# A change to a kernel

A Trainium2 kernel in raw Bass. Each change is traced through the code before it is run; then its result is given, and at the end why.

## The inputs

From the reference program:

~~~python
kernel_name = 'mk_adaln_ffn_d2_seqx_r8_da0e74'
~~~

The reference program's inputs, by name, type and shape:

~~~text
x: float32 [128, 32, 128]
fside_BxS_0: float32 [128, 32]
cond_1024: float32 [128, 128]
L0_ffn_gate_weight: float32 [8, 128]
L0_ffn_gate_bias: float32 [8]
L0_ffn_up_weights: float32 [8, 64, 128]
L0_ffn_down_weights: float32 [8, 128, 64]
L0_ffn_shared_up_weight: float32 [256, 128]
L0_ffn_shared_down_weight: float32 [128, 256]
L1_cond_Wz: float32 [256, 128]
L1_cond_bz: float32 [128]
L1_cond_Wr: float32 [256, 128]
L1_cond_br: float32 [128]
L1_cond_Wh: float32 [256, 128]
L1_cond_bh: float32 [128]
L1_cond_Wp: float32 [128, 128]
L1_cond_bp: float32 [128]
L1_ffn_ln1_w: float32 [128]
L1_ffn_ln1_b: float32 [128]
L1_ffn_w_qkv: float32 [128, 384]
L1_ffn_w_proj: float32 [128, 128]
L1_ffn_ln2_w: float32 [128]
L1_ffn_ln2_b: float32 [128]
L1_ffn_gate_w: float32 [128, 8]
L1_ffn_gate_b: float32 [8]
L1_ffn_w1: float32 [8, 128, 512]
L1_ffn_w2: float32 [8, 512, 128]
~~~

## The kernel

This version passes the check below. Parts that the changes do not touch are left out, as marked.

~~~python
import concourse.bass as bass
from concourse import mybir
from contextlib import ExitStack
F32 = mybir.dt.float32
BF16 = mybir.dt.bfloat16
I32 = mybir.dt.int32
ALU = mybir.AluOpType
ACT = mybir.ActivationFunctionType
AX = mybir.AxisListType
P = 128
B, N, D = 128, 32, 128
T = B * N
G = T // P
BG = P // N
MU, TOL, EPS, ITERS = 0.1, 1e-9, 1e-12, 31
HALF = G // 2
HB = HALF * BG
class Memory:
    def __init__(self, nc, ctx):
        self.nc, self.ctx = nc, ctx
    def sb(self, name, shape, dt=F32):
        return self.ctx.enter_context(self.nc.sbuf_tensor(name, shape, dt))
    def ps(self, name, shape, dt=F32):
        return self.ctx.enter_context(self.nc.psum_tensor(name, shape, dt))
    def sem(self, name):
        return self.ctx.enter_context(self.nc.semaphore(name))
class Chain:
    def __init__(self, eng, sem, start=0):
        self.eng, self.sem, self.n = eng, sem, start
    def step(self, ins):
        ins.then_inc(self.sem, 1)
        self.n = self.n + 1
        self.eng.wait_ge(self.sem, self.n)
def high_halves(t):
    return t[:].bitcast(BF16).rearrange("p k (m two) -> p k m two", two=2)[:, :, :, 1]
def constants(nc, mem, keep):
    ident = keep.sb("ident", [P, P])
# ... lines 38 to 42 left out
    ident_b = keep.sb("ident_b", [P, P], BF16)
    made = mem.sem("const_made")
    with nc.Block() as block:
        @block.gpsimd
        def _(pool):
# ... lines 48 to 57 left out
            for t, width in ((same_batch, N), (own_batch, 1)):
                v = t[:].rearrange("p (b n) -> p b n", n=width)
                c.step(g.memset(t[:], 1.0))
                c.step(g.affine_select(out=v, in_=v, compare_op=ALU.is_ge, fill=0.0, base=0,
                                       pattern=[[-N, BG], [0, width]], channel_multiplier=1))
                c.step(g.affine_select(out=v, in_=v, compare_op=ALU.is_ge, fill=0.0, base=N - 1,
                                       pattern=[[N, BG], [0, width]], channel_multiplier=-1))
    return ident, ident_b, same_batch, own_batch, ones, neg_tol, rounds
def sinkhorn(nc, io, consts, K, KT, u_last, v_last, early, x_n, zeros, sorted_x, cleared):
    ident, ident_b, same_batch, own_batch, ones, neg_tol, rounds = consts
    with ExitStack() as ctx:
        mem = Memory(nc, ctx)
# ... lines 70 to 85 left out
        still = mem.sb("still", [1, 2, ITERS])
# ... lines 87 to 98 left out
        Kv = K[:].rearrange("p (g m) -> p g m", m=D)
        KTv = KT[:].rearrange("p (b n) -> p b n", n=N)
        with nc.Block() as block:
            @block.sync
            def _(sp):
                sp.dma_start(KT[:], io["x_t"]).then_inc(s["xt_in"], 16)
                sp.dma_start(Kv, xv).then_inc(s["x_in"], 16)
                sp.dma_start(c_t[:], io["cond_t"]).then_inc(s["cr_in"], 16)
                sp.dma_start(r_t[:], io["r_t"]).then_inc(s["cr_in"], 16)
                sp.dma_start(early.wx[:], io["gru_wx"].rearrange("(g p) d -> p g d", p=P)).then_inc(early.gru_in, 16)
                sp.dma_start(early.wh[:], io["gru_wh"].rearrange("(g p) d -> p g d", p=P)).then_inc(early.gru_in, 16)
                sp.dma_start(early.wp[:], io["gru_wp"]).then_inc(early.gru_in, 16)
                sp.dma_start(early.bias[:], io["gru_b"]).then_inc(early.gru_in, 16)
                sp.dma_start(early.h_in[:], io["cond_t"]).then_inc(early.gru_in, 16)
# ... lines 113 to 124 stand in the diff
                nc.scalar.activation(KT[:], KT[:], ACT.Exp, scale=-1.0 / MU).then_inc(s["kt_exp"], 1)
                act.wait_ge(s["x_in"], 16)
                nc.scalar.activation(K[:], K[:], ACT.Exp, scale=-1.0 / MU).then_inc(s["k_exp"], 1)
                act.wait_ge(s["k_scaled"], 1)
                nc.scalar.copy(ktp[:, 0, :], KT[:]).then_inc(s["part1"], 1)
                act.wait_ge(s["k_scaled"], 2)
                nc.scalar.copy(kp[:, 0, :], K[:]).then_inc(s["part1"], 1)
            @block.tensor
            def _(pe):
                pe.wait_ge(s["ksum_ready"], 1)
                nc.tensor.matmul(ps_v[0][:, 0:B], ones[:], ktsum[:], start=True, stop=True).then_inc(s["sums_mm"], 1)
                pe.wait_ge(s["ksum_ready"], 2)
                nc.tensor.matmul(ps_v[1][:, 0:G], same_batch[:], ksum[:], start=True, stop=True).then_inc(s["sums_mm"], 1)
# ... lines 138 to 255 left out
        with nc.Block() as block:
            @block.tensor
            def _(pe):
                nc.tensor.matmul(ps_v[0][0:1, 0:ITERS], ones[:, 0:1], moved[:], start=True, stop=True).then_inc(s["overs"], 1)
            @block.vector
            def _(dve):
                v = nc.vector
                c = Chain(dve, s["kdone"])
                dve.wait_ge(s["overs"], 1)
                c.step(v.tensor_scalar(still[:, 0, :], ps_v[0][0:1, 0:ITERS], 0.0, float(2 * ITERS), ALU.is_gt, ALU.mult))
                c.step(v.tensor_tensor(still[:, 1, :], still[:, 0, :], rounds[:], ALU.add))
                c.step(v.tensor_reduce(stop[:], still[:, 1, :], AX.X, ALU.min))
                c.step(v.tensor_scalar(stop_i[:], stop[:], float(ITERS), None, ALU.min))
# ... lines 269 to 283 stand in the diff
        pair_lo = mem.sb("pair_lo", [P, 2 * G, 2])
        best = mem.sb("best", [P, 2 * G])
        second = mem.sb("second", [P, 2 * G])
        third = mem.sb("third", [P, 2 * G])
        gmask = mem.sb("gmask", [P, G, 2])
        eq = mem.sb("eq", [P, G, E])
# ... lines 290 to 509 stand in the diff
                            hidden(p)
                        else:
                            output(p)
                def from_x(t):
                    if t % STEPS == 0:
                        pe.wait_ge(y_read, t // STEPS + 1)
                    if t >= 1:
                        pe.wait_ge(z_done, t)
# ... lines 518 to 531 stand in the diff
                        h = h_in[:]
                    else:
                        pe.wait_ge(y_done, t)
# ... lines 535 to 603 stand in the diff
                            dve.wait_ge(h_done, q)
                        h = h_in[:]
                    else:
                        dve.wait_ge(y_done, t)
                        h = ys[:, t - 1, :]
                    tt(rh[:], gate[:, R, :], h, ALU.mult).then_inc(rh_done, 1)
                    dve.wait_ge(z_done, t + 1)
                    c.step(tt(zh[:], gate[:, Z, :], h, ALU.mult))
                    c.step(tt(kept[:], h, zh[:], ALU.subtract))
# ... lines 613 to 620 stand in the diff
        self.mean = mem.sb(name + "_mean", [P, N])
        self.var = mem.sb(name + "_var", [P, N])
        self.a = mem.sb(name + "_a", [P, N])
        self.root = mem.sb(name + "_root", [P, N])
        self.rstd = mem.sb(name + "_rstd", [P, N])
# ... lines 626 to 633 left out
        c.step(v.scalar_tensor_tensor(out=self.var[:], in0=self.var[:], scalar=1.0 / D, in1=self.a[:],
                                      op0=ALU.mult, op1=ALU.add))
# ... lines 636 to 642 left out
TC = 4
CHUNKS = N // TC
def norm_first(nc, io, consts, ys, y_nat, xn_t):
    ident = consts[0]
    with ExitStack() as ctx:
        mem = Memory(nc, ctx)
# ... lines 649 to 653 left out
        wb_in, y_mm, y_out, stats, own, rooted, xh_done, x_mm, x_out = (
            mem.sem("a_" + n) for n in ("wb_in", "y_mm", "y_out", "stats", "own", "rooted", "xh_done", "x_mm", "x_out"))
        with nc.Block() as block:
            @block.sync
            def _(sp):
                sp.dma_start(wb[:], io["ln1_wb"]).then_inc(wb_in, 16)
            @block.tensor
            def _(pe):
                for c in range(CHUNKS):
                    if c >= 2:
                        pe.wait_ge(y_out, c - 1)
                    for k in range(TC):
                        last = nc.tensor.transpose(ps_n[c % 2][:, k * D:(k + 1) * D], ys[:, c * TC + k, :], ident[:])
# ... lines 667 to 707 left out
def attention(nc, io, consts, xn_t, o_t):
    ident = consts[0]
    CB = 8
    NC = B // CB
    GR = CB // BG
    J, R, DK = 4, 4, 8
# ... lines 714 to 716 left out
        mem = Memory(nc, ctx)
# ... lines 718 to 731 left out
        ps_t = mem.ps("ps_pt", [P, J * P])
# ... lines 733 to 740 left out
            def _(sp):
                sp.dma_start(w_qkv[:].rearrange("p k d -> p (k d)"), io["w_qkv"]).then_inc(w_in, 16)
# ... lines 743 to 834 left out
                def output(c):
                    act.wait_ge(o_mm, c + 1)
                    nc.scalar.copy(o_t[:, :, bass.ds(c * CB, CB)].rearrange("p n b -> p b n"),
                                   ps_o[:, 0:CT].rearrange("p (b n) -> p b n", n=N)).then_inc(o_out, 1)
# ... lines 839 to 899 left out
E_MOE, HID = 8, 4 * D
TILES = T // P + E_MOE - 1
SLOTS = TILES * P
def project_and_route(nc, io, consts, o_t, x2, xh, slot_i, expert_i, ln2_wb):
    ident, ones = consts[0], consts[4]
    E = E_MOE
    with ExitStack() as ctx:
        mem = Memory(nc, ctx)
        st = NormStats(mem, "ln2")
        w_proj = mem.sb("w_proj", [P, D])
        gate_w = mem.sb("gate_w1", [P, E])
        gate_b = mem.sb("gate_b1", [P, E])
        prefer = mem.sb("prefer1", [P, E])
        before = mem.sb("before", [P, P])
# ... lines 914 to 916 left out
        logits = mem.sb("logits1", [P, N, E])
        top = mem.sb("top1", [P, N])
        eq = mem.sb("eq1", [P, N, E])
        hot = mem.sb("hot1", [P, N, E])
        count = mem.sb("count1", [P, E, N])
# ... lines 922 to 928 left out
        ps_p = [mem.ps(f"ps_pr{k}", [P, TC * D]) for k in range(2)]
        ps_x = [mem.ps(f"ps_xt{k}", [P, TC * B]) for k in range(2)]
        ps_l = mem.ps("ps_lg", [P, N, E])
        ps_r = mem.ps("ps_rank", [P, N, E])
        ps_c = mem.ps("ps_count", [P, N, E])
        names = ("w_in", "made", "p_mm", "x2_done", "stats", "own", "rooted", "xh_done", "x_mm", "xn_out", "l_mm",
                 "hot_done", "r_mm")
        w_in, made, p_mm, x2_done, stats, own, rooted, xh_done, x_mm, xn_out, l_mm, hot_done, r_mm = (
            mem.sem("r_" + n) for n in names)
        with nc.Block() as block:
            @block.sync
            def _(sp):
                sp.dma_start(w_proj[:], io["w_proj"]).then_inc(w_in, 16)
                sp.dma_start(gate_w[:], io["gate_w1"]).then_inc(w_in, 16)
                sp.dma_start(gate_b[:], io["gate_b1"].broadcast_to([P, E])).then_inc(w_in, 16)
                sp.dma_start(ln2_wb[:], io["ln2_wb"]).then_inc(w_in, 16)
# ... lines 945 to 987 left out
            def _(act):
                act.wait_ge(stats, 1)
                nc.scalar.activation(st.root[:], st.var[:], ACT.Sqrt).then_inc(rooted, 1)
                act.wait_ge(w_in, 64)
                for c in range(CHUNKS):
                    act.wait_ge(x_mm, c + 1)
                    if c >= 2:
                        act.wait_ge(l_mm, c - 1)
                    nc.scalar.activation(xn[:, c % 2, :], ps_x[c % 2][:], ACT.Identity, scale=ln2_wb[:, 0:1],
                                         bias=ln2_wb[:, 1:2]).then_inc(xn_out, 1)
# ... lines 998 to 1050 left out
def experts(nc, io, consts, x1, x2, xh, slot_i, expert_i, ln2_wb, w1, w2, w_ready, sorted_x, sorted_y, cleared):
    ident = consts[0]
    Q = HID // P
    LEAD = 3
    with ExitStack() as ctx:
        mem = Memory(nc, ctx)
# ... lines 1057 to 1062 left out
        ps_h = [mem.ps(f"m_h{k}", [P, HID]) for k in range(2)]
        ps_t = [mem.ps(f"m_t{k}", [P, HID]) for k in range(2)]
        ps_y = [mem.ps(f"m_y{k}", [P, 512]) for k in range(2)]
# ... lines 1066 to 1070 left out
        with nc.Block() as block:
# ... lines 1072 to 1168 left out
            def _(dve):
# ... lines 1170 to 1185 left out
                for c in range(CHUNKS):
                    here = x2[:, c * TC:(c + 1) * TC, :]
                    dve.wait_ge(r_mm, c + 1)
                    v.tensor_tensor(here, ps_h[c % 2][:].rearrange("p (t d) -> p t d", d=D), here, ALU.add).then_inc(r_out, 1)
                for c in range(CHUNKS):
                    here = x2[:, c * TC:(c + 1) * TC, :]
# ... lines 1192 to 1194 left out
                    v.tensor_tensor(here, here, xh[:, c * TC:(c + 1) * TC, :], ALU.add).then_inc(summed, 1)
        with nc.Block() as block:
            @block.sync
            def _(sp):
                for c in range(CHUNKS):
                    sp.dma_start(io["out"].rearrange("b t d -> b (t d)")[:, c * TC * D:(c + 1) * TC * D],
                                 x2[:, c * TC:(c + 1) * TC, :].rearrange("p t d -> p (t d)")).then_inc(out_done, 16)
                sp.wait_ge(out_done, 16 * CHUNKS)
def adaln_ffn(nc, io):
    with ExitStack() as ctx:
        keep = Memory(nc, ctx)
        buf_a = keep.sb("buf_a", [P, T])
        buf_b = keep.sb("buf_b", [P, T])
# ... lines 1208 to 1214 stand in the diff
        slot_i = keep.sb("slot_i", [P, N], I32)
        expert_i = keep.sb("expert_i", [P, TILES], I32)
        ln2_wb = keep.sb("ln2_wb", [P, 2])
        early = EarlyWeights(keep)
        sorted_x = nc.dram_tensor("sorted_x", (SLOTS, D), F32, kind="Internal").ap()
        sorted_y = nc.dram_tensor("sorted_y", (SLOTS, D), F32, kind="Internal").ap()
# ... lines 1221 to 1227 stand in the diff
        rows = buf_a[:].rearrange("p (t d) -> p t d", d=D)
# ... lines 1229 to 1235 stand in the diff
        experts(nc, io, consts, buf_x1, x2, rows, slot_i, expert_i, ln2_wb, w1, w2, w_ready, sorted_x, sorted_y, cleared)
def kernel(**inputs):
    import numpy as np
    import concourse.bacc as bacc
    from concourse.bass_utils import run_bass_kernel_spmd as run
# ... lines 1241 to 1243 left out
    wz, wr, wh = (a[f"L1_cond_W{k}"] for k in "zrh")
# ... lines 1245 to 1270 left out
    io = {k[3:]: nc.dram_tensor(k, v.shape, F32, kind="ExternalInput").ap() for k, v in laid.items()}
# ... lines 1272 to 1274 left out
~~~

## The check

Each version is built for the chip and then run in the instruction-level simulator with its race detector on. The run must end, and the outputs must be finite and agree with the reference within bounds. A version can fail by a data race, a semaphore race, a deadlock, NaN or inf, wrong values, a read of memory that it has not written, or a refusal by the build. The simulator fills memory that was never written with NaN and refuses most reads of bytes that still belong to an earlier tile.

## Change 1, to the kernel above

~~~diff
--- before.py
+++ after.py
@@ -113,12 +113,16 @@
                 sp.dma_start(early.up[:], io["up0_t"]).then_inc(early.ffn_in, 16)
                 sp.dma_start(early.down[:], io["down0_t"].rearrange("(j p) d -> p j d", p=P)).then_inc(early.ffn_in, 16)
                 sp.dma_start(x_n[:], io["x_nt"]).then_inc(early.ffn_in, 16)
+                sp.dma_start(early.gate_w[:], io["gate_w0_t"]).then_inc(early.gate_in, 16)
+                sp.dma_start(early.gate_b[:], io["gate_b0"].broadcast_to([P, 8])).then_inc(early.gate_in, 16)
                 sp.wait_ge(s["zeroed"], 1)
                 sp.dma_start(sorted_x.rearrange("(j p) d -> p j d", p=P),
                              zeros[:, None, :].broadcast_to([P, TILES, D])).then_inc(cleared, 16)
             @block.gpsimd
             def _(pool):
                 nc.gpsimd.memset(zeros[:], 0.0).then_inc(s["zeroed"], 1)
+                nc.gpsimd.iota(early.prefer[:], pattern=[[-1, 8]], base=8, channel_multiplier=0,
+                               allow_small_or_imprecise_dtypes=True).then_inc(early.pref, 1)
             @block.scalar
             def _(act):
                 act.wait_ge(s["xt_in"], 16)
@@ -269,15 +273,80 @@
                 k = v.value_load(stop_i[0:1, 0:1], min_val=0, max_val=ITERS)
                 c.step(v.tensor_reduce(u_last[:], u_hist[:, k + 1, :].rearrange("p (g b) -> p g b", b=BG), AX.X, ALU.add))
                 c.step(v.tensor_tensor(v_last[:], v_hist[:, k, :], c_t[:], ALU.mult))
-def plan_tokens(nc, io, consts, K, KT, u_last, v_last, cw_t, pt_n):
-    ident, ident_b = consts[0], consts[1]
+class EarlyWeights:
+    def __init__(self, mem):
+        self.wx = mem.sb("gru_wx", [P, 3, D])
+        self.wh = mem.sb("gru_wh", [P, 3, D])
+        self.wp = mem.sb("gru_wp", [P, D])
+        self.bias = mem.sb("gru_b", [P, 4])
+        self.h_in = mem.sb("h_in", [P, B])
+        self.up = mem.sb("up0", [P, 6 * P])
+        self.down = mem.sb("down0", [P, 6, D])
+        self.gate_w = mem.sb("gate_w0", [P, 8])
+        self.gate_b = mem.sb("gate_b0", [P, 8])
+        self.prefer = mem.sb("prefer0", [P, 8])
+        self.gru_in = mem.sem("gru_in")
+        self.ffn_in = mem.sem("ffn_in")
+        self.gate_in = mem.sem("gate_in")
+        self.pref = mem.sem("pref")
+class Schedule:
+    J, JR, STEPS = 6, 4, 4
+    ORDER = (4, 5, 0, 1, 2, 3)
+    QS = N // STEPS
+    PAIRS = QS * J
+    UPS_FIRST = 12
+    DOWNS_FIRST = 8
+    ACT_CAP = 3
+    RELUS = 3
+    def __init__(self):
+        ups = [("up", p) for p in range(self.UPS_FIRST, self.PAIRS)]
+        downs = [("down", p) for p in range(self.DOWNS_FIRST, self.PAIRS)]
+        left = []
+        for k in range(max(len(ups), len(downs))):
+            left += ups[k:k + 1] + downs[k:k + 1]
+        self.slots = [left[3 * t:3 * t + 3] for t in range(N)]
+        self.shared = [self.ORDER[p % self.J] >= self.JR for p in range(self.PAIRS)]
+        self.act_at = [[] for _ in range(N)]
+        self.gate_at = [[] for _ in range(N + 1)]
+        self.add_at = [[] for _ in range(N)]
+        waiting, carried = [], []
+        for t in range(N):
+            fresh = carried
+            carried = []
+            for k, (what, p) in enumerate(self.slots[t]):
+                if what == "up":
+                    (fresh if k == 0 else carried).append(p)
+                elif p % self.J == self.J - 1:
+                    self.add_at[t].append(p // self.J)
+            waiting += [("relu", p) for p in fresh] + [("square", p) for p in fresh if not self.shared[p]]
+            self.act_at[t], waiting = waiting[:self.ACT_CAP], waiting[self.ACT_CAP:]
+            self.gate_at[t + 1] = [p for what, p in self.act_at[t] if what == ("relu" if self.shared[p] else "square")]
+        assert not waiting and not carried
+        lead = list(range(self.UPS_FIRST))
+        late = [p for p in lead if not self.shared[p]]
+        self.relus = self.count([lead] + [[p for what, p in ops if what == "relu"] for ops in self.act_at])
+        self.squares = self.count([lead] + [[p for what, p in ops if what == "square"] for ops in self.act_at])
+        self.late = late[self.JR:self.JR + 2]
+        self.late_at = [late[self.JR + 2 + k:self.JR + 3 + k] for k in range(N)]
+        self.gates = self.count([late[:self.JR + 2]] + [x + y for x, y in zip(self.late_at, self.gate_at)])
+    def count(self, groups):
+        order = [p for group in groups for p in group]
+        return {p: k + 1 for k, p in enumerate(order)}
+def plan_ffn_gru(nc, io, consts, K, KT, u_last, v_last, pt_n, x_n, x1, ys, early, w1, w2, w_ready):
+    ident = consts[0]
     E, GE = 8, 4
     CH = 4
+    W = 512
+    CB = CH * BG
+    Z, R, C = range(3)
+    S = Schedule()
+    J, JR, STEPS, QS, PAIRS, ORDER = S.J, S.JR, S.STEPS, S.QS, S.PAIRS, S.ORDER
+    SLOTS_H = S.UPS_FIRST + 2
+    wx, wh, wp, bias, h_in, up, down = early.wx, early.wh, early.wp, early.bias, early.h_in, early.up, early.down
+    gate_w, gate_b, prefer = early.gate_w, early.gate_b, early.prefer
+    cw_d = nc.dram_tensor("cw_d", (E, T), F32, kind="Internal").ap()
     with ExitStack() as ctx:
         mem = Memory(nc, ctx)
-        gate_w = mem.sb("gate_w", [P, E])
-        gate_b = mem.sb("gate_b", [P, E])
-        prefer = mem.sb("prefer", [P, E])
         scores = mem.sb("scores", [P, G, E])
         biased = mem.sb("biased", [P, G, E])
         pair_hi = mem.sb("pair_hi", [P, 2 * G, 2])
@@ -290,220 +359,91 @@
         top = mem.sb("top", [P, G])
         hot = mem.sb("hot", [P, 2, G, E])
         cw = mem.sb("cw", [P, G, E])
-        cw_left = mem.sb("cw_left", [P, G, E])
-        cw_parts = mem.sb("cw_parts", [P, G, E, 3], BF16)
-        ps_t = [mem.ps(f"ps_t{h}", [P, 512]) for h in range(2)]
-        ps_l = mem.ps("ps_l", [P, G, E])
-        ps_c = [mem.ps(f"ps_c{h}", [3 * E, 1024], BF16) for h in range(2)]
-        gate_in, pref, scaled, t_mm, pt_ready, turned, l_mm, scored, dve_s, split, c_mm, c_copied = (
-            mem.sem(n) for n in ("gate_in", "pref", "scaled", "t_mm", "pt_ready", "pt_turned", "l_mm", "scored", "rt_dve", "split",
-                                 "c_mm", "c_copied"))
-        with nc.Block() as block:
-            @block.sync
-            def _(sp):
-                sp.dma_start(gate_w[:], io["gate_w0_t"]).then_inc(gate_in, 16)
-                sp.dma_start(gate_b[:], io["gate_b0"].broadcast_to([P, E])).then_inc(gate_in, 16)
-            @block.gpsimd
-            def _(pool):
-                nc.gpsimd.iota(prefer[:], pattern=[[-1, E]], base=E, channel_multiplier=0,
-                               allow_small_or_imprecise_dtypes=True).then_inc(pref, 1)
-            @block.tensor
-            def _(pe):
-                pe.wait_ge(gate_in, 32)
-                for c in range(G // CH):
-                    pe.wait_ge(scaled, c + 1)
-                    if c >= 2:
-                        pe.wait_ge(pt_ready, c - 1)
-                    for g in range(CH):
-                        gg = c * CH + g
-                        last = nc.tensor.transpose(ps_t[c % 2][:, g * P:(g + 1) * P], K[:, gg * P:(gg + 1) * P], ident[:])
-                    last.then_inc(t_mm, 1)
-                for c in range(G // CH):
-                    pe.wait_ge(pt_ready, c + 1)
-                    for gg in range(c * CH, (c + 1) * CH):
-                        last = nc.tensor.matmul(ps_l[:, gg, :], KT[:, gg * P:(gg + 1) * P], gate_w[:], start=True, stop=True)
-                last.then_inc(l_mm, 1)
-                pe.wait_ge(split, 1)
-                for c in range(G // 8):
-                    if c >= 2:
-                        pe.wait_ge(c_copied, c - 1)
-                    for g in range(8):
-                        last = nc.tensor.transpose(ps_c[c % 2][:, g * P:(g + 1) * P],
-                                                   cw_parts[:, c * 8 + g].rearrange("p e k -> p (e k)"), ident_b[:])
-                    last.then_inc(c_mm, 1)
-            @block.scalar
-            def _(act):
-                by_token = pt_n[:].rearrange("p (n b) -> p n b", b=B)
-                for c in range(G // CH):
-                    act.wait_ge(pt_ready, c + 1)
-                    nc.scalar.copy(by_token[:, :, c * CH * BG:(c + 1) * CH * BG].rearrange("p n b -> p b n"),
-                                   KT[:, c * CH * P:(c + 1) * CH * P].rearrange("p (b n) -> p b n", n=N)).then_inc(turned, 1)
-                act.wait_ge(l_mm, 1)
-                nc.scalar.activation(scores[:], ps_l[:], ACT.Sigmoid).then_inc(scored, 1)
-                cw_by_token = cw_t[:].rearrange("e (n b) -> e n b", b=B)
-                for c in range(G // 8):
-                    act.wait_ge(c_mm, c + 1)
-                    nc.scalar.copy(cw_by_token[:, :, c * 8 * BG:(c + 1) * 8 * BG].rearrange("e n b -> e b n"),
-                                   ps_c[c % 2][:].rearrange("e (b n) -> e b n", n=N)).then_inc(c_copied, 1)
-            @block.vector
-            def _(dve):
-                v = nc.vector
-                Kv = K[:].rearrange("p (g m) -> p g m", m=D)
-                W = CH * P
-                NB = CH * BG
-                for c in range(G // CH + 1):
-                    if c < G // CH:
-                        v.tensor_tensor(Kv[:, c * CH:(c + 1) * CH, :], Kv[:, c * CH:(c + 1) * CH, :],
-                                        u_last[:, c * CH:(c + 1) * CH, None].broadcast_to([P, CH, D]),
-                                        ALU.mult).then_inc(scaled, 1)
-                    if c >= 1:
-                        b = c - 1
-                        dve.wait_ge(t_mm, b + 1)
-                        v.tensor_tensor(KT[:, b * W:(b + 1) * W].rearrange("p (b n) -> p b n", n=N),
-                                        ps_t[b % 2][:].rearrange("p (b n) -> p b n", n=N),
-                                        v_last[:, b * NB:(b + 1) * NB, None].broadcast_to([P, NB, N]),
-                                        ALU.mult).then_inc(pt_ready, 1)
-                c = Chain(dve, dve_s)
-                dve.wait_ge(scored, 1)
-                dve.wait_ge(pref, 1)
-                dve.wait_ge(gate_in, 32)
-                c.step(v.tensor_tensor(biased[:], scores[:], gate_b[:, None, :].broadcast_to([P, G, E]), ALU.add))
-                quad = biased[:].rearrange("p g (q h w) -> p (g q) h w", q=2, w=2)
-                c.step(v.tensor_tensor(pair_hi[:], quad[:, :, :, 0], quad[:, :, :, 1], ALU.max))
-                c.step(v.tensor_tensor(pair_lo[:], quad[:, :, :, 0], quad[:, :, :, 1], ALU.min))
-                c.step(v.tensor_tensor(best[:], pair_hi[:, :, 0], pair_hi[:, :, 1], ALU.max))
-                c.step(v.tensor_tensor(second[:], pair_hi[:, :, 0], pair_hi[:, :, 1], ALU.min))
-                c.step(v.tensor_tensor(third[:], pair_lo[:, :, 0], pair_lo[:, :, 1], ALU.max))
-                c.step(v.tensor_tensor(second[:], second[:], third[:], ALU.max))
-                c.step(v.tensor_tensor(best[:], best[:], second[:], ALU.add))
-                gs = best[:].rearrange("p (g q) -> p g q", q=2)
-                c.step(v.tensor_tensor(gmask[:, :, 0], gs[:, :, 0], gs[:, :, 1], ALU.is_ge))
-                c.step(v.tensor_tensor(gmask[:, :, 1], gs[:, :, 0], gs[:, :, 1], ALU.is_lt))
-                c.step(v.tensor_tensor(biased[:].rearrange("p g (q w) -> p (g q) w", q=2),
-                                       biased[:].rearrange("p g (q w) -> p (g q) w", q=2),
-                                       gmask[:].rearrange("p g q -> p (g q)")[:, :, None].broadcast_to([P, 2 * G, GE]), ALU.mult))
-                for n in range(2):
-                    c.step(v.tensor_reduce(top[:], biased[:], AX.X, ALU.max))
-                    c.step(v.tensor_tensor(eq[:], biased[:], top[:, :, None].broadcast_to([P, G, E]), ALU.is_equal))
-                    c.step(v.tensor_tensor(eq[:], eq[:], prefer[:, None, :].broadcast_to([P, G, E]), ALU.mult))
-                    c.step(v.tensor_reduce(top[:], eq[:], AX.X, ALU.max))
-                    c.step(v.tensor_tensor(hot[:, n], eq[:], top[:, :, None].broadcast_to([P, G, E]), ALU.is_equal))
-                    if n == 0:
-                        c.step(v.scalar_tensor_tensor(out=biased[:], in0=hot[:, 0], scalar=-1e30, in1=biased[:],
-                                                      op0=ALU.mult, op1=ALU.add))
-                c.step(v.tensor_tensor(hot[:, 0], hot[:, 0], hot[:, 1], ALU.add))
-                c.step(v.tensor_tensor(cw[:], hot[:, 0], scores[:], ALU.mult))
-                c.step(v.tensor_reduce(top[:], cw[:], AX.X, ALU.add))
-                c.step(v.tensor_scalar(top[:], top[:], 1e-20, None, ALU.add))
-                c.step(v.reciprocal(top[:], top[:]))
-                c.step(v.tensor_tensor(cw[:], cw[:], top[:, :, None].broadcast_to([P, G, E]), ALU.mult))
-                c.step(v.tensor_scalar(cw[:], cw[:], 2.5, None, ALU.mult))
-                c.step(v.tensor_copy(cw_parts[:, :, :, 0], cw[:]))
-                c.step(v.tensor_tensor(cw_left[:], cw[:], cw_parts[:, :, :, 0], ALU.subtract))
-                c.step(v.tensor_copy(cw_parts[:, :, :, 1], cw_left[:]))
-                v.tensor_tensor(cw_parts[:, :, :, 2], cw_left[:], cw_parts[:, :, :, 1], ALU.subtract).then_inc(split, 1)
-class EarlyWeights:
-    def __init__(self, mem):
-        self.wx = mem.sb("gru_wx", [P, 3, D])
-        self.wh = mem.sb("gru_wh", [P, 3, D])
-        self.wp = mem.sb("gru_wp", [P, D])
-        self.bias = mem.sb("gru_b", [P, 4])
-        self.h_in = mem.sb("h_in", [P, B])
-        self.up = mem.sb("up0", [P, 6 * P])
-        self.down = mem.sb("down0", [P, 6, D])
-        self.gru_in = mem.sem("gru_in")
-        self.ffn_in = mem.sem("ffn_in")
-def ffn_and_gru(nc, io, pt_n, x_n, cw_t, x1, ys, early, w1, w2, w_ready):
-    J, JR, W = 6, 4, 512
-    STEPS = 4
-    QS = N // STEPS
-    PAIRS = QS * J
-    AHEAD = J + 2
-    LAG = 2
-    Z, R, C = range(3)
-    wx, wh, wp, bias, h_in, up, down = early.wx, early.wh, early.wp, early.bias, early.h_in, early.up, early.down
-    with ExitStack() as ctx:
-        mem = Memory(nc, ctx)
-        spread = mem.sb("spread", [24, JR, 2, 64], BF16)
-        relu = mem.sb("relu", [P, 3, W])
-        rc = mem.sb("rc", [P, 2, W])
-        gated = mem.sb("gated", [P, 3, W])
+        relu = mem.sb("relu", [P, S.RELUS, W])
+        act2 = mem.sb("act2", [P, SLOTS_H, W])
+        cw_b = mem.sb("cw_b", [P, 2, JR, W])
         gate = mem.sb("gate", [P, 3, B])
         rh = mem.sb("rh", [P, B])
         zh = mem.sb("zh", [P, B])
         kept = mem.sb("kept", [P, B])
         fresh = mem.sb("fresh", [P, B])
-        ps_h = [mem.ps(f"ps_h{h}", [P, W]) for h in range(2)]
-        ps_cw = mem.ps("ps_cw", [P, W])
-        ps_y = mem.ps("ps_y", [P, W])
+        ps_h = [mem.ps(f"ps_h{k}", [P, W]) for k in range(2)]
+        ps_y = [mem.ps(f"ps_y{k}", [P, W]) for k in range(2)]
         ps_r = mem.ps("ps_gr", [P, 512])
         ps_z = mem.ps("ps_gz", [P, 512])
         ps_c = [mem.ps(f"ps_gc{k}", [P, 512]) for k in range(2)]
         ps_p = ps_c[1]
-        made, h_mm, cw_mm, y_mm, h_read, cw_read, g_ready, y_read = (
-            mem.sem("f_" + n) for n in ("made", "h_mm", "cw_mm", "y_mm", "h_read", "cw_read", "g_ready", "y_read"))
+        ps_t = ps_c
+        ps_l = ps_r[:, 0:G * E].rearrange("p (g e) -> p g e", e=E)
+        ps_w = (ps_z, ps_c[0], ps_c[1])
+        cw_t = K[0:E, :]
+        cw_nb = cw_t.rearrange("e (n b) -> e n b", b=B)
+        pt_nb = pt_n[:].rearrange("p (n b) -> p n b", b=B)
+        scaled, t_mm, pt_ready, turned, l_mm, scored, dve_s, weighed, w_mm, w_even, w_odd, w_out, w_back0, w_back1 = (
+            mem.sem("p_" + n) for n in ("scaled", "t_mm", "pt_ready", "turned", "l_mm", "scored", "dve", "weighed", "w_mm",
+                                        "w_even", "w_odd", "w_out", "w_back0", "w_back1"))
+        w_back = (w_back0, w_back1)
+        h_mm, y_mm, relu_done, squared, gated, y_read = (
+            mem.sem("f_" + n) for n in ("h_mm", "y_mm", "relu_done", "squared", "gated", "y_read"))
         gates_mm, c_mm, p_mm, r_done, z_done, c_done, h_done, rh_done, y_done, own = (
             mem.sem("g_" + n) for n in ("gates_mm", "c_mm", "p_mm", "r_done", "z_done", "c_done", "h_done", "rh_done",
                                         "y_done", "own"))
-        def in_step(t):
-            first = (t // STEPS) * J + AHEAD
-            slots = []
-            for n in range(3 * (t % STEPS), 3 * (t % STEPS) + 3):
-                p = first + n // 2
-                if n % 2 == 0:
-                    slots.append(("up", p + LAG))
-                else:
-                    slots.append(("down", p))
-            real = [x if x[1] < PAIRS else None for x in slots]
-            return [x for x in real[:1] if x], [x for x in real[1:] if x]
-        lead = [("up", p) for p in range(LAG)]
-        for p in range(AHEAD):
-            lead += [("up", p + LAG), ("down", p)]
         with nc.Block() as block:
             @block.sync
             def _(sp):
-                sp.dma_start(w1[:], io["w1"]).then_inc(w_ready, 16)
-                sp.dma_start(w2[:], io["w2"]).then_inc(w_ready, 16)
-            @block.gpsimd
-            def _(pool):
-                g = nc.gpsimd
-                c = Chain(pool, made)
-                c.step(g.memset(spread[:], 1.0))
-                c.step(g.affine_select(out=spread[:], in_=spread[:], compare_op=ALU.is_ge, fill=0.0, base=0,
-                                       pattern=[[-6, JR], [-3, 2], [0, 64]], channel_multiplier=1))
-                c.step(g.affine_select(out=spread[:], in_=spread[:], compare_op=ALU.is_ge, fill=0.0, base=2,
-                                       pattern=[[6, JR], [3, 2], [0, 64]], channel_multiplier=-1))
-                for p in range(PAIRS):
-                    q, j = divmod(p, J)
-                    pool.wait_ge(h_read, p + 1)
-                    if p >= 3:
-                        pool.wait_ge(y_mm, p - 2)
-                    other = relu[:, p % 3, :]
-                    if j < JR:
-                        pool.wait_ge(cw_read, q * JR + j + 1)
-                        other = rc[:, j % 2, :]
-                    g.tensor_tensor(gated[:, p % 3, :], relu[:, p % 3, :], other, ALU.mult).then_inc(g_ready, 1)
+                sp.wait_ge(w_even, G // CH // 2)
+                sp.wait_ge(w_odd, G // CH // 2)
+                sp.dma_start(cw_d[:, 0:2 * W], cw_t[:, 0:2 * W]).then_inc(w_out, 16)
+                sp.dma_start(cw_d[:, 2 * W:T], cw_t[:, 2 * W:T]).then_inc(w_out, 16)
+                for q in range(QS):
+                    tok = slice(q * W, (q + 1) * W)
+                    sp.wait_ge(w_out, 32)
+                    if q >= 2:
+                        sp.wait_ge(gated, S.gates[(q - 1) * J - 1])
+                    for half in range(2):
+                        sp.dma_start(cw_b[half * 64:half * 64 + 64, q % 2],
+                                     cw_d[:, tok].rearrange("(j h) w -> h j w", h=2)[half][None].broadcast_to([64, JR, W])
+                                     ).then_inc(w_back[q % 2], 16)
+                    if q == 1:
+                        sp.dma_start(w1[:], io["w1"]).then_inc(w_ready, 16)
+                        sp.dma_start(w2[:], io["w2"]).then_inc(w_ready, 16)
             @block.tensor
             def _(pe):
                 mm = nc.tensor.matmul
+                def turn_plan(c):
+                    pe.wait_ge(scaled, c + 1)
+                    if c >= 2:
+                        pe.wait_ge(pt_ready, c - 1)
+                    for gg in range(c * CH, (c + 1) * CH):
+                        last = nc.tensor.transpose(ps_t[c % 2][:, (gg - c * CH) * P:(gg - c * CH + 1) * P],
+                                                   K[:, gg * P:(gg + 1) * P], ident[:])
+                    last.then_inc(t_mm, 1)
+                def logits(c):
+                    pe.wait_ge(pt_ready, c + 1)
+                    for gg in range(c * CH, (c + 1) * CH):
+                        last = mm(ps_l[:, gg, :], KT[:, gg * P:(gg + 1) * P], gate_w[:], start=True, stop=True)
+                    last.then_inc(l_mm, 1)
+                def turn_weights(c):
+                    if c >= 3:
+                        pe.wait_ge(w_odd if c % 2 == 0 else w_even, (c - 3) // 2 + 1)
+                    for g in range(CH):
+                        last = nc.tensor.transpose(ps_w[c % 3][0:E, g * P:(g + 1) * P], cw[:, c * CH + g, :], ident[:])
+                    last.then_inc(w_mm, 1)
                 def hidden(p):
-                    q, j = divmod(p, J)
-                    tok = slice(q * W, (q + 1) * W)
+                    q, k = divmod(p, J)
+                    j = ORDER[k]
                     if p >= 2:
-                        pe.wait_ge(h_read, p - 1)
-                    mm(ps_h[p % 2][:], up[:, j * P:(j + 1) * P], pt_n[:, tok], start=True, stop=True).then_inc(h_mm, 1)
-                    if j < JR:
-                        r = q * JR + j
-                        if r >= 1:
-                            pe.wait_ge(cw_read, r)
-                        mm(ps_cw[:], spread[:, j].rearrange("p a b -> p (a b)"), cw_t[:, tok],
-                           start=True, stop=True).then_inc(cw_mm, 1)
+                        pe.wait_ge(relu_done, S.relus[p - 2])
+                    mm(ps_h[p % 2][:], up[:, j * P:(j + 1) * P], pt_n[:, q * W:(q + 1) * W], start=True, stop=True).then_inc(h_mm, 1)
                 def output(p):
-                    q, j = divmod(p, J)
-                    if j == 0 and q >= 1:
-                        pe.wait_ge(y_read, q)
-                    pe.wait_ge(g_ready, p + 1)
-                    mm(ps_y[:], down[:, j, :], gated[:, p % 3, :], start=j == 0, stop=j == J - 1).then_inc(y_mm, 1)
+                    q, k = divmod(p, J)
+                    if k == 0 and q >= 2:
+                        pe.wait_ge(y_read, q - 1)
+                    if p < S.UPS_FIRST and S.shared[p]:
+                        pe.wait_ge(squared, S.squares[p])
+                    else:
+                        pe.wait_ge(gated, S.gates[p])
+                    mm(ps_y[q % 2][:], down[:, ORDER[k], :], act2[:, p % SLOTS_H, :], start=k == 0, stop=k == J - 1).then_inc(y_mm, 1)
                 def ffn(slots):
                     for what, p in slots:
                         if what == "up":
@@ -518,14 +458,29 @@
                     mm(ps_r[:, 0:B], wx[:, R, :], x1[:, t, :], start=True, stop=False)
                     mm(ps_z[:, 0:B], wx[:, Z, :], x1[:, t, :], start=True, stop=False)
                     mm(ps_c[t % 2][:, 0:B], wx[:, C, :], x1[:, t, :], start=True, stop=False)
+                pe.wait_ge(early.gate_in, 32)
+                for c in range(G // CH):
+                    turn_plan(c)
+                    if c >= 1:
+                        logits(c - 1)
+                logits(G // CH - 1)
                 pe.wait_ge(early.ffn_in, 48)
-                pe.wait_ge(made, 3)
-                ffn(lead)
+                pe.wait_ge(turned, G // CH)
+                for p in range(S.UPS_FIRST):
+                    hidden(p)
+                for p in (0, 1):
+                    output(p)
+                pe.wait_ge(weighed, 1)
+                pe.wait_ge(scored, 1)
+                for c in range(G // CH):
+                    turn_weights(c)
+                for p in range(2, S.DOWNS_FIRST):
+                    output(p)
                 pe.wait_ge(early.gru_in, 80)
                 from_x(0)
                 for t in range(N):
                     q, k = divmod(t, STEPS)
-                    before, after = in_step(t)
+                    slots = S.slots[t]
                     if k == 0:
                         if q >= 1:
                             pe.wait_ge(h_done, q)
@@ -535,69 +490,150 @@
                         h = ys[:, t - 1, :]
                     mm(ps_r[:, 0:B], wh[:, R, :], h, start=False, stop=True).then_inc(gates_mm, 1)
                     mm(ps_z[:, 0:B], wh[:, Z, :], h, start=False, stop=True).then_inc(gates_mm, 1)
-                    ffn(before)
+                    ffn(slots[:1])
                     pe.wait_ge(rh_done, t + 1)
                     mm(ps_c[t % 2][:, 0:B], wh[:, C, :], rh[:], start=False, stop=True).then_inc(c_mm, 1)
                     if t + 1 < N:
                         from_x(t + 1)
-                    if k < STEPS - 1:
-                        ffn(after)
-                    else:
-                        ffn(after[:1])
-                        if q < QS - 1:
-                            pe.wait_ge(y_done, t + 1)
-                            mm(ps_p[:, 0:B], wp[:], ys[:, t, :], start=True, stop=True).then_inc(p_mm, 1)
-                        ffn(after[1:])
+                    ffn(slots[1:2])
+                    if k == STEPS - 1 and q < QS - 1:
+                        pe.wait_ge(y_done, t + 1)
+                        mm(ps_p[:, 0:B], wp[:], ys[:, t, :], start=True, stop=True).then_inc(p_mm, 1)
+                    ffn(slots[2:])
             @block.scalar
             def _(act):
                 fn = nc.scalar.activation
-                def ffn(slots):
-                    for what, p in slots:
-                        if what == "up":
-                            act.wait_ge(h_mm, p + 1)
-                            if p >= 3:
-                                act.wait_ge(g_ready, p - 2)
-                            fn(relu[:, p % 3, :], ps_h[p % 2][:], ACT.Relu).then_inc(h_read, 1)
-                ffn(lead)
+                def rectify(p):
+                    act.wait_ge(h_mm, p + 1)
+                    if p >= S.RELUS:
+                        before = p - S.RELUS
+                        if before in S.squares:
+                            act.wait_ge(squared, S.squares[before])
+                        else:
+                            act.wait_ge(gated, S.gates[before])
+                    fn(relu[:, p % S.RELUS, :], ps_h[p % 2][:], ACT.Relu).then_inc(relu_done, 1)
+                def square(p):
+                    act.wait_ge(relu_done, S.relus[p])
+                    if p >= SLOTS_H:
+                        act.wait_ge(y_mm, p - SLOTS_H + 1)
+                    fn(act2[:, p % SLOTS_H, :], relu[:, p % S.RELUS, :], ACT.Square).then_inc(squared, 1)
+                def ffn(ops):
+                    for what, p in ops:
+                        if what == "relu":
+                            rectify(p)
+                        else:
+                            square(p)
+                for c in range(G // CH):
+                    act.wait_ge(pt_ready, c + 1)
+                    nc.scalar.copy(pt_nb[:, :, c * CB:(c + 1) * CB].rearrange("p n b -> p b n"),
+                                   KT[:, c * CH * P:(c + 1) * CH * P].rearrange("p (b n) -> p b n", n=N)).then_inc(turned, 1)
+                act.wait_ge(l_mm, G // CH)
+                fn(scores[:], ps_l, ACT.Sigmoid).then_inc(scored, 1)
+                for p in range(S.UPS_FIRST):
+                    rectify(p)
+                    square(p)
+                for c in range(0, G // CH, 2):
+                    act.wait_ge(w_mm, c + 1)
+                    nc.scalar.copy(cw_nb[:, :, c * CB:(c + 1) * CB],
+                                   ps_w[c % 3][0:E, :].rearrange("e (b n) -> e n b", n=N)).then_inc(w_even, 1)
                 act.wait_ge(early.gru_in, 80)
                 for t in range(N):
                     q, k = divmod(t, STEPS)
-                    before, after = in_step(t)
                     act.wait_ge(gates_mm, t * 2 + 1)
                     fn(gate[:, R, :], ps_r[:, 0:B], ACT.Sigmoid, bias=bias[:, R:R + 1]).then_inc(r_done, 1)
                     act.wait_ge(gates_mm, t * 2 + 2)
                     fn(gate[:, Z, :], ps_z[:, 0:B], ACT.Sigmoid, bias=bias[:, Z:Z + 1]).then_inc(z_done, 1)
-                    ffn(before)
                     act.wait_ge(c_mm, t + 1)
                     fn(gate[:, C, :], ps_c[t % 2][:, 0:B], ACT.Tanh, bias=bias[:, C:C + 1]).then_inc(c_done, 1)
-                    ffn(after)
+                    ops = S.act_at[t]
                     if k == STEPS - 1 and q < QS - 1:
+                        ffn(ops[:1])
                         act.wait_ge(p_mm, q + 1)
                         fn(h_in[:], ps_p[:, 0:B], ACT.Tanh, bias=bias[:, 3:4]).then_inc(h_done, 1)
+                        ffn(ops[1:])
+                    else:
+                        ffn(ops)
             @block.vector
             def _(dve):
-                tt = nc.vector.tensor_tensor
-                def ffn(slots):
-                    for what, p in slots:
-                        q, j = divmod(p, J)
-                        if what == "up" and j < JR:
-                            r = q * JR + j
-                            dve.wait_ge(h_read, p + 1)
-                            dve.wait_ge(cw_mm, r + 1)
-                            if p >= 2:
-                                dve.wait_ge(g_ready, p - 1)
-                            tt(rc[:, j % 2, :], relu[:, p % 3, :], ps_cw[:], ALU.mult).then_inc(cw_read, 1)
-                        if what == "down" and j == J - 1:
-                            dve.wait_ge(y_mm, p + 1)
-                            tt(x1[:, q * STEPS:(q + 1) * STEPS, :].rearrange("p n b -> p (n b)"), ps_y[:],
-                               x_n[:, q * W:(q + 1) * W], ALU.add).then_inc(y_read, 1)
+                v = nc.vector
+                tt = v.tensor_tensor
+                def gating(p):
+                    q, k = divmod(p, J)
+                    here = act2[:, p % SLOTS_H, :]
+                    if S.shared[p]:
+                        dve.wait_ge(relu_done, S.relus[p])
+                        if p >= SLOTS_H:
+                            dve.wait_ge(y_mm, p - SLOTS_H + 1)
+                        r = relu[:, p % S.RELUS, :]
+                        tt(here, r, r, ALU.mult).then_inc(gated, 1)
+                    else:
+                        dve.wait_ge(squared, S.squares[p])
+                        dve.wait_ge(w_back[q % 2], 32 * (q // 2) + 32)
+                        tt(here, here, cw_b[:, q % 2, ORDER[k], :], ALU.mult).then_inc(gated, 1)
+                def add(q):
+                    dve.wait_ge(y_mm, (q + 1) * J)
+                    tt(x1[:, q * STEPS:(q + 1) * STEPS, :].rearrange("p n b -> p (n b)"), ps_y[q % 2][:],
+                       x_n[:, q * W:(q + 1) * W], ALU.add).then_inc(y_read, 1)
+                Kv = K[:].rearrange("p (g m) -> p g m", m=D)
+                for c in range(G // CH + 1):
+                    if c < G // CH:
+                        tt(Kv[:, c * CH:(c + 1) * CH, :], Kv[:, c * CH:(c + 1) * CH, :],
+                           u_last[:, c * CH:(c + 1) * CH, None].broadcast_to([P, CH, D]), ALU.mult).then_inc(scaled, 1)
+                    if c >= 1:
+                        b = c - 1
+                        dve.wait_ge(t_mm, b + 1)
+                        tt(KT[:, b * W:(b + 1) * W].rearrange("p (b n) -> p b n", n=N),
+                           ps_t[b % 2][:].rearrange("p (b n) -> p b n", n=N),
+                           v_last[:, b * CB:(b + 1) * CB, None].broadcast_to([P, CB, N]), ALU.mult).then_inc(pt_ready, 1)
+                c = Chain(dve, dve_s)
+                dve.wait_ge(early.pref, 1)
+                dve.wait_ge(early.gate_in, 32)
+                dve.wait_ge(scored, 1)
+                c.step(tt(biased[:], scores[:], gate_b[:, None, :].broadcast_to([P, G, E]), ALU.add))
+                quad = biased[:].rearrange("p g (q h w) -> p (g q) h w", q=2, w=2)
+                c.step(tt(pair_hi[:], quad[:, :, :, 0], quad[:, :, :, 1], ALU.max))
+                c.step(tt(pair_lo[:], quad[:, :, :, 0], quad[:, :, :, 1], ALU.min))
+                c.step(tt(best[:], pair_hi[:, :, 0], pair_hi[:, :, 1], ALU.max))
+                c.step(tt(second[:], pair_hi[:, :, 0], pair_hi[:, :, 1], ALU.min))
+                c.step(tt(third[:], pair_lo[:, :, 0], pair_lo[:, :, 1], ALU.max))
+                c.step(tt(second[:], second[:], third[:], ALU.max))
+                c.step(tt(best[:], best[:], second[:], ALU.add))
+                gs = best[:].rearrange("p (g q) -> p g q", q=2)
+                c.step(tt(gmask[:, :, 0], gs[:, :, 0], gs[:, :, 1], ALU.is_ge))
+                c.step(tt(gmask[:, :, 1], gs[:, :, 0], gs[:, :, 1], ALU.is_lt))
+                c.step(tt(biased[:].rearrange("p g (q w) -> p (g q) w", q=2),
+                          biased[:].rearrange("p g (q w) -> p (g q) w", q=2),
+                          gmask[:].rearrange("p g q -> p (g q)")[:, :, None].broadcast_to([P, 2 * G, GE]), ALU.mult))
+                for n in range(2):
+                    c.step(v.tensor_reduce(top[:], biased[:], AX.X, ALU.max))
+                    c.step(tt(eq[:], biased[:], top[:, :, None].broadcast_to([P, G, E]), ALU.is_equal))
+                    c.step(tt(eq[:], eq[:], prefer[:, None, :].broadcast_to([P, G, E]), ALU.mult))
+                    c.step(v.tensor_reduce(top[:], eq[:], AX.X, ALU.max))
+                    c.step(tt(hot[:, n], eq[:], top[:, :, None].broadcast_to([P, G, E]), ALU.is_equal))
+                    if n == 0:
+                        c.step(v.scalar_tensor_tensor(out=biased[:], in0=hot[:, 0], scalar=-1e30, in1=biased[:],
+                                                      op0=ALU.mult, op1=ALU.add))
+                c.step(tt(hot[:, 0], hot[:, 0], hot[:, 1], ALU.add))
+                c.step(tt(cw[:], hot[:, 0], scores[:], ALU.mult))
+                c.step(v.tensor_reduce(top[:], cw[:], AX.X, ALU.add))
+                c.step(v.tensor_scalar(top[:], top[:], 1e-20, None, ALU.add))
+                c.step(v.reciprocal(top[:], top[:]))
+                v.scalar_tensor_tensor(out=cw[:], in0=cw[:], scalar=2.5, in1=top[:, :, None].broadcast_to([P, G, E]),
+                                       op0=ALU.mult, op1=ALU.mult).then_inc(weighed, 1)
+                for b in range(1, G // CH, 2):
+                    dve.wait_ge(w_mm, b + 1)
+                    v.tensor_copy(cw_nb[:, :, b * CB:(b + 1) * CB],
+                                  ps_w[b % 3][0:E, :].rearrange("e (b n) -> e n b", n=N)).then_inc(w_odd, 1)
                 dve.wait_ge(early.ffn_in, 48)
-                ffn(lead)
+                for p in range(2, J):
+                    gating(p)
+                add(0)
+                for p in S.late:
+                    gating(p)
                 dve.wait_ge(early.gru_in, 80)
                 c = Chain(dve, own)
                 for t in range(N):
                     q, k = divmod(t, STEPS)
-                    before, after = in_step(t)
                     dve.wait_ge(r_done, t + 1)
                     if k == 0:
                         if q >= 1:
@@ -613,8 +649,10 @@
                     dve.wait_ge(c_done, t + 1)
                     c.step(tt(fresh[:], gate[:, Z, :], gate[:, C, :], ALU.mult))
                     tt(ys[:, t, :], kept[:], fresh[:], ALU.add).then_inc(y_done, 1)
-                    ffn(before)
-                    ffn(after)
+                    for p in S.late_at[t] + S.gate_at[t]:
+                        gating(p)
+                    for n in S.add_at[t]:
+                        add(n)
 class NormStats:
     def __init__(self, mem, name):
         self.six = mem.sb(name + "_six", [P, N, 6])
@@ -1208,7 +1246,6 @@
         buf_x1 = keep.sb("x1", [P, N, B])
         buf_c = keep.sb("buf_c", [P, T])
         buf_d = keep.sb("buf_d", [P, T])
-        cw_t = keep.sb("cw_t", [24, T], BF16)
         u_last = keep.sb("u_last", [P, G])
         v_last = keep.sb("v_last", [P, B])
         zeros = keep.sb("zeros", [P, D])
@@ -1221,7 +1258,6 @@
         cleared, w_ready = keep.sem("cleared"), keep.sem("w_ready")
         consts = constants(nc, keep, keep)
         sinkhorn(nc, io, consts, buf_a, buf_b, u_last, v_last, early, buf_d, zeros, sorted_x, cleared)
-        plan_tokens(nc, io, consts, buf_a, buf_b, u_last, v_last, cw_t, buf_c)
         w1 = keep.sb("w1", [P, E_MOE * HID])
         w2 = keep.sb("w2", [P, E_MOE * HID])
         ys = buf_a[:].rearrange("p (t b) -> p t b", b=B)
@@ -1229,7 +1265,7 @@
         x2 = buf_b[:].rearrange("p (t d) -> p t d", d=D)
         xn_t = buf_c[:].rearrange("p (b n) -> p b n", n=N)
         o_t = buf_d[:].rearrange("p (n b) -> p n b", b=B)
-        ffn_and_gru(nc, io, buf_c, buf_d, cw_t, buf_x1, ys, early, w1, w2, w_ready)
+        plan_ffn_gru(nc, io, consts, buf_a, buf_b, u_last, v_last, buf_c, buf_d, buf_x1, ys, early, w1, w2, w_ready)
         norm_first(nc, io, consts, ys, x2, xn_t)
         attention(nc, io, consts, xn_t, o_t)
         project_and_route(nc, io, consts, o_t, x2, rows, slot_i, expert_i, ln2_wb)
~~~

### Trace

**Step 1. Hunks in order.**
- Sinkhorn: two more SP loads on `early.gate_in`, and an `iota` into `early.prefer` on `early.pref`.
- `EarlyWeights` moves up and gains three tiles and two semaphores. `Schedule` is new and computes slots and wait counts in Python.
- `plan_tokens` and `ffn_and_gru` merge into `plan_ffn_gru`. The new tiles are `act2`, `cw_b` and DRAM `cw_d`. `ps_t`, `ps_l` and `ps_w` alias the GRU banks, and `cw_t` becomes `K[0:8]`.
- The SP, PE, ACT and DVE programs are rewritten, and GpSimd's gating work goes away.
- `adaln_ffn`: the kept `cw_t` goes, and one call replaces two.

**Step 2. Sinkhorn loads and space.** Two DMAs of 16 give `gate_in` 32, which both PE and DVE wait for. The `iota` gives `pref` 1, which DVE awaits. PSUM holds two `ps_h`, two `ps_y`, `ps_r`, `ps_z` and two `ps_c`, eight banks in all. SBUF in the new phase: five 16 KiB buffers, 32 KiB of w1/w2, about 10 KiB of early weights, 53.5 KiB of FFN/GRU tiles, 8 KiB of routing and a few KiB of constants come to about 187 KiB, against roughly 208 KiB usable in the Trainium skill's SBUF page. Both places close.

**Step 3. Are the aliased banks reused before they are read?** `turn_plan(c)` reuses `ps_c[c % 2]` after `pt_ready >= c - 1`. `logits(7)` waits for `pt_ready` 8, so both `ps_c` banks are drained before `turn_weights(1)` and `turn_weights(2)`. `turn_weights(3)` writes `ps_z` after `w_even >= 1`, c = 4 waits for `w_odd >= 1`, and c = 7 for `w_odd`'s counterpart `w_even >= 3`, whose third increment is c = 4. `ps_r` is freed by `pe.wait_ge(scored, 1)`. `from_x(0)` follows `output(2)`, which needs a gating that waited on `w_back[0] >= 32`, hence on all of `w_even` and `w_odd`. These orders hold.

**Step 4. Can `ys` overwrite `cw_t` while it is still being copied?** Both live in `buf_a`. SP waits for `w_even` 4 and `w_odd` 4, copies to `cw_d`, and waits for `w_out` 32 before it issues `cw_b`. DVE waits for `w_back[0]` 32 in `gating(2)`, before its first `ys` write. `cw_b[:, q % 2]` is refilled at q = 2 after `gates[5]`, the last gating of q = 0. Each fill adds 32, matching `32 * (q // 2) + 32`. The expert index `(j h)` matches the old `spread` pattern, which gave e = 2j + h. No race appears here.

**Step 5. The schedule, first trips.** `PAIRS` is 8 * 6 = 48. The ups are 12..47 (36 of them), the downs 8..47 (40). `left` starts u12, d8, u13, d9, and so on. Shared pairs have p % 6 in {0, 1}. `late` is 2, 3, 4, 5, 8, 9, 10, 11; `S.late` is [8, 9], with 10 and 11 in trips 0 and 1.

| t | slots | act_at | gate_at[t+1] |
|---|---|---|---|
| 0 | u12 d8 u13 | r12 | 12 |
| 1 | d9 u14 d10 | r13 | 13 |
| 2 | u15 d11 u16 | r14 r15 s14 | 14 |
| 3 | d12 u17 d13 | s15 r16 s16 | 15, 16 |
| 4 | u18 d14 u19 | r17 r18 s17 | 18, 17 |
| 5 | d15 u20 d16 | r19 | 19 |

Nothing is left in `waiting` after t = 3, and the pattern repeats every four trips with six pairs. d12 at t = 3 needs a gating of DVE trip 1, d15 at t = 5 one of trip 4, and d18 at t = 7 one of trip 5. Each down that runs before `c_mm` has its gating in an earlier trip. `hidden(16)` in trip 2 needs relu 14, which ACT does after `c_mm` of trip 2, already issued. The early trips can run.

**Step 6. Ring slots and adds.** `act2` has 14 slots. `square(14)` waits for `y_mm` 1, after `output(0)`; `square(22)` waits for `y_mm` 9, after d8 at t = 0. `add(1)` is at t = 2, before `from_x(4)` in trip 3; `add(4)` is at t = 14, before `from_x(16)` in trip 15. `ps_y[0]` for q = 2 waits for `y_read` 1. These close.

**Step 7. Does the tail keep the same lag?** The ups run out at k = 35: u47 is item 70 and d43 item 71. From there the downs are packed without ups between them: d44, d45, d46, d47 are items 72, 73, 74, 75. By the period:

- t = 22: u45 d41 u46; ACT does r44 r45 s44, so `gate_at[23]` = [44].
- t = 23: d42 u47 d43; u47 is at k = 1, so it goes to `carried`. ACT does s45 r46 s46, so `gate_at[24]` = [45, 46].
- t = 24: d44 d45 d46; `fresh` = [47]; ACT does r47 s47, so `gate_at[25]` = [47].
- t = 25: `left[75:78]` is [d47] alone.

d45 at t = 24 is in `slots[1:2]`, after `c_mm` of that trip, and its gating is in DVE trip 24. That one can be met.

**Step 8. d47 in trip 25.** It is the first slot, so it is run by `ffn(slots[:1])`, ahead of `pe.wait_ge(rh_done, t + 1)` and the matmul that increments `c_mm`. Pair 47 has p % 6 = 5, `ORDER[5]` = 3, not shared, so `output(47)` executes `pe.wait_ge(gated, S.gates[47])`. The count is 8 late + 36 = 44, the final gating.

Who raises `gated` to 44? Only DVE, in `for p in S.late_at[t] + S.gate_at[t]` at t = 25. In program order that stands after `dve.wait_ge(c_done, t + 1)` with value 26. ACT raises `c_done` to 26 only after `act.wait_ge(c_mm, 26)`. PE issues the 26th `c_mm` matmul only after `ffn(slots[:1])`.

So PE waits for DVE, DVE for ACT, and ACT for PE. No other instruction increments `gated`, `c_done` or `c_mm`. `assert not waiting and not carried` does not catch this, because it checks that work is placed, not when.

**Step 9. Correction and remaining places.** In step 3 the c = 7 wait is `w_even >= (7 - 3) // 2 + 1 = 3`, on c = 4's reader, which is an even reader on ACT; the wording there was clumsy but the order is right. The final call hunk passes the arguments in the signature's order.

**Step 10. Weighing.** The routing and aliasing parts are ordered by printed waits. The cycle in trip 25 does not depend on timing: it follows from fixed program orders and fixed counts, and no earlier fault was found in the printed lines. The forecast is a run that stops in trip 25 with PE at `output(47)`, DVE at `c_done` 26 and ACT at `c_mm` 26.

Verdict before the run: it deadlocks (chance of passing: 4 in 100).

### Result

The version deadlocked.

~~~text
DeadlockException: Deadlock detected!
simulate(): machine quiescent with 54 timeline(s) still parked — deadlock:
  core 0 I-1282: parked on SemWait { wait: SyncWait { sync_type: semaphore, id: 151, ant_name: Some("f_gated"), wait_mode: sem_ge_imm, wait_value: Some(44), wait_reg: None }, receive_overhead_ns: 29 }
  core 0 I-1775: parked on SemWait { wait: SyncWait { sync_type: semaphore, id: 154, ant_name: Some("g_c_mm"), wait_mode: sem_ge_imm, wait_value: Some(26), wait_reg: None }, receive_overhead_ns: 8 }
[cut]
~~~

## Trying a fix

Step 8 found it: `f_gated` 44 is PE's wait in `output(47)`, and `g_c_mm` 26 is ACT's wait in trip 25. The rest is cut. A repair must run that down after DVE's trip 25; moving it to trip 26 leaves every other slot alone.

~~~diff
--- before.py
+++ after.py
@@ -306,4 +306,6 @@
             left += ups[k:k + 1] + downs[k:k + 1]
         self.slots = [left[3 * t:3 * t + 3] for t in range(N)]
+        last = (len(left) - 1) // 3
+        self.slots[last:last + 2] = [[], self.slots[last]]
         self.shared = [self.ORDER[p % self.J] >= self.JR for p in range(self.PAIRS)]
         self.act_at = [[] for _ in range(N)]
~~~

`last` is 75 // 3 = 25, so trip 25 is empty and d47 opens trip 26. Its gating runs in DVE trip 25, whose `c_done` 26 no longer waits for `output(47)`. `add(7)` moves to DVE trip 26, still ahead of `from_x(28)` in PE trip 27. Gating counts and list lengths stay the same. What remains is a race or value fault in late trips or in later phases that the deadlock hid. Chance of passing: 88 in 100.

The patched version passed the check.

The pass confirms that with trip 25 empty and d47 opening trip 26 the run ends with correct values; the patched version was not run on a chip. It cures the fault and gives up only d47's place one trip earlier, with `add(7)`. "A repair must run that down after DVE's trip 25" is too strict: in PE's trip 25, behind the `c_mm` matmul, as `slots[1:2]`, it would do too.

## Why change 1 failed

The rule comes from the code: each engine runs its program in order, so a wait must be met by work that is not placed behind that same wait, either in the same program or through the waits of other engines.

Before the change, `in_step` left holes where the ups ran out, so the downs kept their spacing, and GpSimd did the final gating multiply in a program without GRU waits, though it still waited for ACT's `h_read` and, where `j < JR`, for DVE's `cw_read`.

A chip would hang too, though that was not run: the code fixes the cycle, and the Trainium skill's page on debugging hangs lists unsatisfiable semaphore waits as a cause.

The trace in hindsight. Step 8 decided it, and step 7 supplied the tail that it needed.

The failing run got as far as trip 25, which fits step 5's finding that the early trips can run. The patched version's pass bears out, for the simulator, the bank reuse of step 3, the `cw_t` and `ys` order of step 4 and that the tiles of step 2 fit, since the patch moves only the last down and its add.

To carry over. When work is spread over loop trips by a computed schedule, run the last trips by hand as well as the first. Where one kind of item runs out and the other packs denser, check that each consumer's producer does not sit behind a step that the consumer itself blocks.
